# A change to a kernel

A Trainium2 kernel in raw Bass. Each change is traced through the code before it is run; then its result is given, and at the end why.

## The inputs

From the reference program:

~~~python
kernel_name = 'mk_vit_tower_d1_tok_img2048_r4_e84625'
_drawn_inputs = setup_inputs
def setup_inputs(seed: int=0):
    np.random.seed(seed)
    _w = jnp.asarray
    def _rec_inputs():
        import jax
        import jax.numpy as jnp
        _rk = jax.random.key(seed)
        x = -0.00178296 + 0.498989 * jax.random.normal(jax.random.fold_in(_rk, 1), (32, 256, 64, 2), jnp.float32)
        return x
    x = _rec_inputs()
    def _L0_tok_setup():
        import jax, jax.numpy as jnp
        import numpy as np
        H, N, CCH, LLEN = (256, 64, 1, 512)
        key = jax.random.key(seed)
        k1, k2 = jax.random.split(key, 2)
        log_dt = jax.random.uniform(k1, (H,), jnp.float32, float(np.log(0.001)), float(np.log(0.1)))
        C = 0.5 * jax.random.normal(k2, (CCH, H, N, 2), jnp.float32)
        log_w_real = jnp.full((H, N), float(np.log(0.5)), jnp.float32)
        w_imag = jnp.broadcast_to(np.pi * jnp.arange(N, dtype=jnp.float32), (H, N)) + jnp.zeros((H, N), jnp.float32)
        return {'C': C, 'log_dt': log_dt, 'log_w_real': log_w_real, 'w_imag': w_imag, 'L': LLEN}
    _L0_tok_all = _L0_tok_setup()
    _L0_tok_in = {k: v for k, v in _L0_tok_all.items() if k in ('log_dt', 'log_w_real', 'w_imag')}
    del _L0_tok_all
    def _L0_attn_setup():
        import jax, jax.numpy as jnp
        import numpy as np
        key = jax.random.key(seed)
        B, C, N = (8, 64, 512)
        x = jax.random.normal(key, (B, C, N), dtype=jnp.float32)
        return {'x': x}
    _L0_attn_all = _L0_attn_setup()
    _L0_attn_in = {k: v for k, v in _L0_attn_all.items() if k in ()}
    del _L0_attn_all
    def _L0_ffn_setup():
        import jax, jax.numpy as jnp
        import numpy as np
        B, S, D, E, FF, TOPK = (4, 512, 512, 8, 128, 2)
        key = jax.random.key(seed)
        k0, k1, k2, k3, k4 = jax.random.split(key, 5)
        x = jax.random.normal(k0, (B, S, D), dtype=jnp.float32)
        router_w = jax.random.normal(k1, (E, D), dtype=jnp.float32) * 0.02
        w1 = jax.random.normal(k2, (E, D, FF), dtype=jnp.float32) * 0.02
        w2 = jax.random.normal(k3, (E, FF, D), dtype=jnp.float32) * 0.02
        w3 = jax.random.normal(k4, (E, D, FF), dtype=jnp.float32) * 0.02
        return {'x': x, 'router_w': router_w, 'w1': w1, 'w2': w2, 'w3': w3}
    _L0_ffn_all = _L0_ffn_setup()
    _L0_ffn_in = {k: v for k, v in _L0_ffn_all.items() if k in ('router_w', 'w1', 'w2', 'w3')}
    del _L0_ffn_all
    return {'x': x, 'L0_tok_log_dt': _L0_tok_in['log_dt'], 'L0_tok_log_w_real': _L0_tok_in['log_w_real'], 'L0_tok_w_imag': _L0_tok_in['w_imag'], 'L0_ffn_router_w': _L0_ffn_in['router_w'], 'L0_ffn_w1': _L0_ffn_in['w1'], 'L0_ffn_w2': _L0_ffn_in['w2'], 'L0_ffn_w3': _L0_ffn_in['w3']}
def setup_inputs(seed=0):
    import zlib
    import numpy as np
    out = dict(_drawn_inputs(seed))
    spreads = {'L0_tok_log_w_real': (-0.6931471824645996, 0.2)}
    factors = {'L0_ffn_router_w': 3.686, 'L0_ffn_w1': 3.312, 'L0_ffn_w2': 3.242, 'L0_ffn_w3': 3.251}
    for name, (base, spread) in spreads.items():
        noise = np.random.default_rng([zlib.crc32(name.encode()), seed]).standard_normal(out[name].shape)
        drawn = base * np.exp(spread * noise) if base else spread * noise
        out[name] = jnp.asarray(drawn.astype(out[name].dtype))
    for name, factor in factors.items():
        out[name] = (out[name] * factor).astype(out[name].dtype)
    return out
~~~

## The kernel

This version passes the check below. Parts that the changes do not touch are left out, as marked.

~~~python
import math
import concourse.bass as bass
from concourse import mybir
from contextlib import ExitStack
F32 = mybir.dt.float32
BF16 = mybir.dt.bfloat16
F16 = mybir.dt.float16
I32 = mybir.dt.int32
U32 = mybir.dt.uint32
ALU = mybir.AluOpType
ACT = mybir.ActivationFunctionType
AX_X = mybir.AxisListType.X
P = 128
FINE = 128
FINE_LO = 16
EPS = 1e-5
DMA = 16
TURN = 6.2831850
HALF_TURN = 3.1415925
ROUND = 12582912.0
LOG2E = 1.0 / math.log(2.0)
TWO_PI = 2.0 * math.pi
LN2_PARTS = (0.693359375, math.log(2.0) - 0.693359375)
TWO_PI_PARTS = (6.28125, 1.9340515136718750e-3, TWO_PI - 6.28125 - 1.9340515136718750e-3)
TAYLOR = [1.0 / math.factorial(k) for k in range(7, 0, -1)]
HALVINGS = 6
EXPM1_LOW = -32.0
FIRST_UPS = 2
GROUP = 8
class Chain:
    def __init__(self, engine, semaphore, start=0):
        self.engine, self.semaphore, self.start, self.count = engine, semaphore, start, 0
    def step(self, instruction, held=None):
        self.count += 1
        instruction.then_inc(self.semaphore, 1)
        self.engine.wait_ge(self.semaphore, self.start + self.count)
        if held is not None:
            self.engine.sem_inc(held, 1)
def transpose(nc, out, in_, ident, start=True, stop=True):
    return nc.tensor.matmul(out, in_, ident, is_transpose=True, start=start, stop=stop, skip_group_check=True)
def load_c(sp, D, T, g, p, c_here):
    N = D["w_imag"].shape[0]
    for half in range(2):
        for exchanged in range(2):
            sp.dma_start(T["c"][p][half * N:(half + 1) * N, exchanged, :, :],
                         D["c"][half ^ exchanged, :, bass.ds(g * GROUP, GROUP), :]).then_inc(c_here[p], DMA)
def build_tables(nc, D, T, sem, c_here):
    H = D["log_dt"].shape[0]
    N = D["w_imag"].shape[0]
    M = T["coarse_b"].shape[1] + 1
    POWERS = [a0 for a0 in range(FINE_LO)] + [FINE_LO * a1 for a1 in range(FINE // FINE_LO)] \
        + [FINE * m for m in range(1, M)]
    HI0 = FINE_LO
    CO0 = HI0 + FINE // FINE_LO
    ALL = len(POWERS)
    LO_HALF = FINE_LO // 2
    def by_power(table):
        return T[table][:].rearrange("p h a -> p a h")
    log_dt_here = sem("log_dt_here")
    inputs_here = sem("inputs_here")
    consts_set = sem("consts_set")
    pool_chain = sem("pool_chain")
    v_chain = sem("v_chain")
    re_ready = sem("re_ready")
    angle_ready = sem("angle_ready")
    decay_ready = sem("decay_ready")
    lo_turns = sem("lo_turns")
    hi_turns = sem("hi_turns")
    sines_ready = sem("sines_ready")
    waves_ready = sem("waves_ready")
    abs_ready = sem("abs_ready")
    v_known = sem("v_known")
    sin_v_ready = sem("sin_v_ready")
    hi_scaled = sem("hi_scaled")
    with nc.Block() as block:
        @block.sync
        def _(sp):
            sp.dma_start(T["logs"][:, 0:H],
                         D["log_dt"].rearrange("(a h) -> a h", a=1).to_broadcast([P, H])).then_inc(log_dt_here, DMA)
            for half in range(2):
                rows = slice(half * N, (half + 1) * N)
                sp.dma_start(T["w_imag"][rows, :], D["w_imag"][:, :]).then_inc(inputs_here, DMA)
                sp.dma_start(T["decay"][rows, :], D["log_w_real"][:, :]).then_inc(inputs_here, DMA)
            sp.dma_start(T["router_t"][:], D["router_t"].rearrange("(k p) e -> p k e", p=P)).then_inc(inputs_here, DMA)
            for g in range(2):
                load_c(sp, D, T, g, g, c_here)
        @block.gpsimd
        def _(pool):
            G = nc.gpsimd
            chain = Chain(pool, pool_chain)
            chain.step(G.memset(T["ident"][:], 0.0))
            chain.step(G.affine_select(out=T["ident"][:], in_=T["ident"][:], compare_op=ALU.not_equal, fill=1.0,
                                       base=0, pattern=[[-1, P]], channel_multiplier=1))
            chain.step(G.iota(T["ids_int"][:], pattern=[[1, T["expert_ids"].shape[1]]], base=0, channel_multiplier=0))
            G.tensor_copy(T["ident_b"][:], T["ident"][:]).then_inc(consts_set, 1)
            G.tensor_copy(T["ident16"][:], T["ident"][:]).then_inc(consts_set, 1)
            pool.wait_ge(inputs_here, 5 * DMA)
            rest = T["router_t"][:]
            for part in range(3):
                now = T["router_parts"][:, :, part, :]
                chain.step(G.tensor_copy(now, rest))
                if part < 2:
                    chain.step(G.tensor_tensor(rest, rest, now, ALU.subtract))
            G.tensor_copy(T["expert_ids"][:], T["ids_int"][:]).then_inc(consts_set, 1)
            G.memset(T["minus_half"][:], -0.5).then_inc(consts_set, 1)
            G.memset(T["quarter"][:], 0.5 * HALF_TURN).then_inc(consts_set, 1)
            pool.wait_ge(waves_ready, 1)
            hi = slice(HI0, CO0)
            G.tensor_tensor(T["cosine"][:, hi, :], T["cosine"][:, hi, :], T["size"][:, hi, :], ALU.mult)
            G.tensor_tensor(T["frac"][:, hi, :], T["frac"][:, hi, :], T["size"][:, hi, :], ALU.mult).then_inc(hi_scaled, 1)
            co = slice(CO0, ALL)
            G.tensor_tensor(T["coarse_a"], T["cosine"][:, co, :], T["size"][:, co, :], ALU.mult)
            G.tensor_tensor(T["coarse_b"][:], T["frac"][:, co, :], T["size"][:, co, :], ALU.mult)
            def low_cosines(some):
                G.tensor_tensor(by_power("lo_cos")[:, some, :], T["cosine"][:, some, :], T["size"][:, some, :], ALU.mult)
            pool.wait_ge(waves_ready, 2)
            low_cosines(slice(0, LO_HALF))
            pool.wait_ge(hi_scaled, 1)
            pool.wait_ge(v_known, 1)
            for to, v in (("sin_vi", "vi"), ("sin_vr", "vr")):
                G.tensor_tensor(T[to], T["frac"][:, hi, :], T[v][:].unsqueeze(1).to_broadcast([P, CO0 - HI0, H]), ALU.mult)\
                    .then_inc(sin_v_ready, 1)
            low_cosines(slice(LO_HALF, FINE_LO))
        @block.vector
        def _(dve):
            V = nc.vector
            step = Chain(dve, v_chain).step
            def horner(q, r):
                step(V.tensor_scalar(q, r, TAYLOR[0], None, ALU.mult))
                for c in TAYLOR[1:]:
                    step(V.scalar_tensor_tensor(out=q, in0=q, scalar=c, in1=r, op0=ALU.add, op1=ALU.mult))
            V.memset(T["signed_turn"][0:N, :], -TURN).then_inc(consts_set, 1)
            V.memset(T["signed_turn"][N:P, :], TURN).then_inc(consts_set, 1)
            dve.wait_ge(log_dt_here, DMA)
            x, k, r, dt, ki = (T[n][:] for n in ("logs", "k", "r", "dt", "ki"))
# ... lines 136 to 149 left out
            step(V.scalar_tensor_tensor(out=rad, in0=k, scalar=-TWO_PI_PARTS[0], in1=im, op0=ALU.mult, op1=ALU.add))
            for part in TWO_PI_PARTS[1:]:
                step(V.scalar_tensor_tensor(out=rad, in0=k, scalar=-part, in1=rad, op0=ALU.mult, op1=ALU.add))
            step(V.tensor_scalar(turns, rad, 1.0 / TWO_PI, None, ALU.mult))
            dve.wait_ge(decay_ready, 1)
            step(V.scalar_tensor_tensor(out=re, in0=decay, scalar=-1.0, in1=dt, op0=ALU.mult, op1=ALU.mult))
            V.sem_inc(re_ready, 1)
            step(V.tensor_scalar(rad, rad, HALF_TURN, -HALF_TURN, ALU.min, ALU.max))
            V.sem_inc(angle_ready, 1)
            for first, end, done in ((HI0, ALL, hi_turns), (0, HI0, lo_turns)):
                for i in range(first, end):
                    last = V.tensor_scalar(T["whole"][:, i, :], turns, float(POWERS[i]), ROUND, ALU.mult, ALU.add)
                step(last)
                step(V.tensor_scalar(T["whole"][:, first:end, :], T["whole"][:, first:end, :], ROUND, None, ALU.subtract))
                for i in range(first, end):
                    last = V.scalar_tensor_tensor(out=T["frac"][:, i, :], in0=turns, scalar=float(POWERS[i]),
                                                  in1=T["whole"][:, i, :], op0=ALU.mult, op1=ALU.subtract)
                last.then_inc(done, 1)
            y, e = T["y"][:], T["e"][:]
            step(V.tensor_scalar(y, re, EXPM1_LOW, 0.5 ** HALVINGS, ALU.max, ALU.mult))
            horner(e, y)
            for _ in range(HALVINGS):
                step(V.scalar_tensor_tensor(out=e, in0=e, scalar=2.0, in1=e, op0=ALU.add, op1=ALU.mult))
            dve.wait_ge(sines_ready, 1)
            s, sh, er, ei = (T[n][:] for n in ("s", "sh", "er", "ei"))
            step(V.tensor_tensor(sh, sh, sh, ALU.mult))
            step(V.scalar_tensor_tensor(out=er, in0=e, scalar=1.0, in1=sh, op0=ALU.add, op1=ALU.mult))
            step(V.scalar_tensor_tensor(out=er, in0=er, scalar=-2.0, in1=e, op0=ALU.mult, op1=ALU.add))
# ... lines 178 to 181 left out
            step(V.tensor_tensor(d, d, t, ALU.add))
            step(V.reciprocal(d, d))
            step(V.tensor_tensor(gr, ei, wi, ALU.mult))
            step(V.tensor_tensor(t, er, decay, ALU.mult))
            step(V.tensor_tensor(gr, gr, t, ALU.subtract))
            step(V.tensor_tensor(gi, ei, decay, ALU.mult))
            step(V.tensor_tensor(t, er, wi, ALU.mult))
            step(V.tensor_tensor(gi, gi, t, ALU.add))
            lo, hi = slice(0, N), slice(N, P)
            vr, vi = T["vr"], T["vi"]
            step(V.scalar_tensor_tensor(out=vr[lo, :], in0=gr[lo, :], scalar=2.0, in1=d[lo, :], op0=ALU.mult, op1=ALU.mult))
            step(V.scalar_tensor_tensor(out=vi[lo, :], in0=gi[lo, :], scalar=-2.0, in1=d[lo, :], op0=ALU.mult, op1=ALU.mult))
            step(V.scalar_tensor_tensor(out=vr[hi, :], in0=gi[hi, :], scalar=2.0, in1=d[hi, :], op0=ALU.mult, op1=ALU.mult))
            step(V.scalar_tensor_tensor(out=vi[hi, :], in0=gr[hi, :], scalar=2.0, in1=d[hi, :], op0=ALU.mult, op1=ALU.mult))
            V.sem_inc(v_known, 1)
            dve.wait_ge(waves_ready, 2)
            step(V.tensor_tensor(by_power("lo_sin"), T["frac"][:, 0:HI0, :], T["size"][:, 0:HI0, :], ALU.mult))
            dve.wait_ge(hi_scaled, 1)
            co = T["cosine"][:, HI0:CO0, :]
            for to, v in (("hi_a", vr), ("hi_b", vi)):
                step(V.tensor_tensor(T[to], co, v[:].unsqueeze(1).to_broadcast([P, CO0 - HI0, H]), ALU.mult))
            dve.wait_ge(sin_v_ready, 1)
            V.tensor_tensor(T["hi_a"], T["hi_a"], T["sin_vi"], ALU.subtract)
            dve.wait_ge(sin_v_ready, 2)
            V.scalar_tensor_tensor(out=T["hi_b"], in0=T["hi_b"], scalar=-1.0, in1=T["sin_vr"],
                                   op0=ALU.mult, op1=ALU.subtract)
        @block.scalar
        def _(act):
            S = nc.scalar
            act.wait_ge(inputs_here, 5 * DMA)
            S.activation(T["decay"][:], T["decay"][:], ACT.Exp).then_inc(decay_ready, 1)
            act.wait_ge(re_ready, 1)
            for i in range(ALL):
                S.activation(T["size"][:, i, :], T["re"][:], ACT.Exp, scale=float(POWERS[i]))
            act.wait_ge(angle_ready, 1)
            S.activation(T["s"][:], T["rad"][:], ACT.Sin)
            S.activation(T["sh"][:], T["rad"][:], ACT.Sin, scale=0.5).then_inc(sines_ready, 1)
            act.wait_ge(consts_set, 7)
            for n, (turns, part) in enumerate(((hi_turns, slice(HI0, ALL)), (lo_turns, slice(0, HI0)))):
                act.wait_ge(turns, 1)
                S.activation(T["cosine"][:, part, :], T["frac"][:, part, :], ACT.Abs).then_inc(abs_ready, 1)
                act.wait_ge(abs_ready, n + 1)
                S.activation(T["frac"][:, part.start:min(part.stop, CO0), :], T["frac"][:, part.start:min(part.stop, CO0), :], ACT.Sin, scale=TURN)
                if n == 0:
                    S.activation(T["frac"][:, CO0:ALL, :], T["frac"][:, CO0:ALL, :], ACT.Sin,
                                 scale=T["signed_turn"][:, 0:1])
                S.activation(T["cosine"][:, part, :], T["cosine"][:, part, :], ACT.Sin, scale=-TURN,
                             bias=T["quarter"][:, 0:1]).then_inc(waves_ready, 1)
def mix_tokens(nc, D, T, W, PS, sem, c_here):
    H = D["log_dt"].shape[0]
    N = D["w_imag"].shape[0]
    M = T["coarse_b"].shape[1] + 1
    B = D["c"].shape[3]
    GROUPS = H // GROUP
    HALF = GROUP // 2
    A1 = FINE // FINE_LO
    ROWS = 2 * A1 + M - 1
# ... lines 239 to 248 left out
    def c_count(g, p):
        return (g - p) * 2 * DMA + 4 * DMA
    def low(table, q):
        return T[table][:, bass.ds(q * HALF, HALF), :].unsqueeze(2).to_broadcast([P, HALF, A1, FINE_LO])
    def kept_high(q):
        return T["hi_b"][:, :, bass.ds(q * HALF, HALF)].rearrange("p a h -> p h a")\
            .unsqueeze(3).to_broadcast([P, HALF, A1, FINE_LO])
    def stage(p):
        return W["stage"][p][:, 0:ROWS * GROUP].rearrange("p (a h) -> p a h", a=ROWS)
    def staged_high(p, first, s):
        return stage(p)[:, first:first + A1, s * HALF:(s + 1) * HALF].rearrange("p a h -> p h a")\
            .unsqueeze(3).to_broadcast([P, HALF, A1, FINE_LO])
    def staged_coarse(p):
        return stage(p)[:, 2 * A1:ROWS, :].unsqueeze(3).to_broadcast([P, M - 1, GROUP, B])
    def kept_coarse(g):
        return T["coarse_b"][:, :, bass.ds(g * GROUP, GROUP)].unsqueeze(3).to_broadcast([P, M - 1, GROUP, B])
    def over_steps(c):
        return c.unsqueeze(1).to_broadcast([P, M - 1, GROUP, B])
    turned = W["turned"][:, 0:(M - 1) * GROUP * B].rearrange("p (m h b) -> p m h b", m=M - 1, h=GROUP)
    with nc.Block() as block:
        @block.sync
        def _(sp):
            with sp.Fori(1, GROUPS // 2) as i:
                for p in range(2):
                    for readers in (p_first, p_part_ready, c_copied):
                        sp.wait_ge(readers, 2 * i + p - 1)
                    load_c(sp, D, T, 2 * i + p, p, c_here)
        @block.gpsimd
        def _(pool):
            G = nc.gpsimd
            def p_part(g, p, first):
                pool.wait_ge(c_here[p], c_count(g, p))
                if not first:
                    pool.wait_ge(p_ready, g)
                G.tensor_tensor(W["p_part"][:], kept_coarse(g), over_steps(T["c"][p][:, 1, :, :]), ALU.mult)\
                    .then_inc(p_part_ready, 1)
            def q_part(g, first):
                if not first:
                    pool.wait_ge(products_ready, 2 * g - 1)
                G.tensor_tensor(W["q_part"][0][:], kept_high(2 * g), low("lo_sin", 2 * g), ALU.mult)\
                    .then_inc(q_part_ready, 1)
            p_part(0, 0, True)
            q_part(0, True)
            p_part(1, 1, False)
            q_part(1, False)
            p_part(2, 0, False)
            with pool.Fori(1, GROUPS // 2 - 1) as i:
                for p in range(2):
                    q_part(2 * i + p, False)
                    p_part(2 * i + p + 1, 1 - p, False)
            q_part(GROUPS - 2, False)
            p_part(GROUPS - 1, 1, False)
            q_part(GROUPS - 1, False)
        @block.scalar
        def _(act):
            S = nc.scalar
            def put_stage(g, p, first):
                if not first:
                    act.wait_ge(q_part_too, g - 1)
                S.activation(stage(p), T["high"][:, :, bass.ds(g * GROUP, GROUP)], ACT.Copy).then_inc(staged, 1)
            def copy_c(g, p, first):
                act.wait_ge(c_here[p], c_count(g, p))
                if not first:
                    act.wait_ge(products_ready, 2 * (g - 1))
                S.activation(W["p"][p][:, 0, :, :], T["c"][p][:, 0, :, :], ACT.Copy).then_inc(c_copied, 1)
            def store(g, p):
                for s in range(2):
                    q = 2 * g + s
                    act.wait_ge(products_ready, q + 1)
                    S.activation(T["h_t"][:, :, :, bass.ds(q * HALF, HALF)].rearrange("a b m h -> a h m b"),
                                 PS[2 * p + s][:].rearrange("a (h m b) -> a h m b", h=HALF, m=M), ACT.Copy)\
                        .then_inc(products_stored, 1)
            put_stage(0, 0, True)
            put_stage(1, 1, True)
            copy_c(0, 0, True)
            copy_c(1, 1, True)
            with act.Fori(0, GROUPS // 2 - 1) as i:
                for p in range(2):
                    put_stage(2 * i + p + 2, p, False)
                    store(2 * i + p, p)
                    copy_c(2 * i + p + 2, p, False)
            store(GROUPS - 2, 0)
            store(GROUPS - 1, 1)
        @block.vector
        def _(dve):
            V = nc.vector
            def p_start(g, p):
                dve.wait_ge(c_here[p], c_count(g, p))
                dve.wait_ge(staged, g + 1)
                if not (isinstance(g, int) and g == 0):
                    dve.wait_ge(p_ready, g)
                V.tensor_tensor(turned, staged_coarse(p), over_steps(T["c"][p][:, 0, :, :]), ALU.mult)\
                    .then_inc(p_first, 1)
            def group(g, p, first, last):
                def q_start(s):
                    q = 2 * g + s
                    if not first:
                        dve.wait_ge(products_ready, q - 1)
                    V.tensor_tensor(W["q"][s][:], staged_high(p, 0, s), low("lo_cos", q), ALU.mult).then_inc(q_ready, 1)
                def q_part(s):
                    q = 2 * g + s
                    V.tensor_tensor(W["q_part"][s][:], staged_high(p, A1, s), low("lo_sin", q), ALU.mult)\
                        .then_inc(q_part_too, 1)
                def p_end():
                    dve.wait_ge(p_part_ready, g + 1)
                    dve.wait_ge(p_first, g + 1)
                    if not first:
                        dve.wait_ge(products_ready, 2 * g - 2)
                    V.tensor_tensor(W["p"][p][:, 1:M, :, :], turned, W["p_part"][:], ALU.add).then_inc(p_ready, 1)
                p_end()
                q_start(0)
                q_start(1)
                q_part(1)
                if not last:
                    p_start(g + 1, 1 - p)
            p_start(0, 0)
            group(0, 0, True, False)
            group(1, 1, False, False)
            with dve.Fori(1, GROUPS // 2 - 1) as i:
                for p in range(2):
                    group(2 * i + p, p, False, False)
            group(GROUPS - 2, 0, False, False)
            group(GROUPS - 1, 1, False, True)
        @block.tensor
        def _(pe):
            def group(g, p, first):
                pe.wait_ge(c_copied, g + 1)
                pe.wait_ge(p_ready, g + 1)
                for s in range(2):
                    q = 2 * g + s
                    pe.wait_ge(q_ready, q + 1)
                    pe.wait_ge((q_part_ready, q_part_too)[s], g + 1)
                    if not first:
                        pe.wait_ge(products_stored, q - 3)
                    for h in range(HALF):
                        for term in ("q", "q_part"):
                            last = nc.tensor.matmul(PS[2 * p + s][:, h * P:(h + 1) * P],
                                                    W[term][s][:, h, :, :].rearrange("p a1 a0 -> p (a1 a0)"),
                                                    W["p"][p][:, :, s * HALF + h, :],
                                                    start=(term == "q"), stop=(term == "q_part"))
                    last.then_inc(products_ready, 1)
            group(0, 0, True)
            group(1, 1, True)
            with pe.Fori(1, GROUPS // 2) as i:
                for p in range(2):
                    group(2 * i + p, p, False)
def tower(nc, D, T, W, PS, sem, out):
    B = D["c"].shape[3]
    E = D["w1"].shape[0]
    L = D["w1"].shape[1]
    M = L // FINE
    HC = D["log_dt"].shape[0] // P
    LC = L // P
    HALF = E // 2
    A, F, G_BANK, O_BANK = PS[0:2], PS[2:6], PS[6], PS[7]
# ... lines 404 to 448 left out
    def row(b, c):
        return W["rows"][:, bass.ds(b, 1), c, :].rearrange("p o l -> p (o l)")
    def run(engine, step):
        def at(t):
            have = lambda b: b if 0 <= b < B else None
            step(have(t), have(t - 1), have(t - 2), have(t + 1))
# ... lines 455 to 460 left out
    with nc.Block() as block:
        @block.sync
        def _(sp):
            def step(t, u, v, a):
                if a is not None and not (isinstance(a, int) and a == 0):
                    sp.wait_ge(x_turned, HC * a)
                    sp.dma_start(W["h"][:], T["h_t"][:, bass.ds(a, 1), :, :].rearrange("a o m h -> a (o m) h"))\
                        .then_inc(h_here, DMA)
                for b, c in ((v, 0), (v, 1)):
                    if b is not None:
                        sp.wait_ge(result_ready, HC * b + c + 1)
                        sp.dma_start(out[bass.ds(b, 1), c * P:(c + 1) * P, :].rearrange("o p l -> (o p) l"),
                                     row(b, c)).then_inc(stored, DMA)
            run(sp, step)
            sp.wait_ge(stored, DMA * HC * B)
        @block.gpsimd
        def _(pool):
            G = nc.gpsimd
            ups = [(half, w, name, e) for half in range(2) for w, name in enumerate(("w1", "w3")) for e in range(HALF)]
            def load_ups(some):
                for half, w, name, e in some:
                    pool.dma_start(W["up"][:, :, half, w, e * P:(e + 1) * P],
                                   D[name][half * HALF + e, :, :].rearrange("(k p) f -> p k f", p=P))\
                        .then_inc(weights_here, DMA)
            load_ups(ups[:FIRST_UPS])
            def step(t, u, v, a):
                def norm(b, n, c):
                    count = HC * b + c + 1
                    scale = W["scale"][:, n, c:c + 1]
                    pool.wait_ge(moments_ready[n], count)
                    pool.sem_inc(pool_held, 1)
                    G.tensor_scalar(scale, W["moments"][:, n, c, 1:2], EPS, None, ALU.add).then_inc(scale_ready[n], 1)
                    pool.wait_ge(scale_ready[n], 2 * count - 1)
                    G.tensor_tensor(scale, scale, T["minus_half"][:], ALU.pow).then_inc(scale_ready[n], 1)
                    pool.wait_ge(scale_ready[n], 2 * count)
                    pool.sem_inc(pool_held, 1)
                    G.tensor_scalar(W["shift"][:, n, c:c + 1], W["moments"][:, n, c, 0:1], -1.0, scale,
                                    ALU.mult, ALU.mult).then_inc(norm_ready[n], 1)
                if a is not None:
                    for c in range(HC):
                        norm(a, 0, c)
                    for c in range(HC):
                        pool.wait_ge(x_hi_ready, HC * a + c + 1)
                        G.tensor_tensor(W["x_lo"][:, c, :], W["whole"][:, c, :], W["x_hi"][:, c, :], ALU.subtract)\
                            .then_inc(x_lo_ready, 1)
                    if isinstance(a, int) and a == 0:
                        load_ups(ups[FIRST_UPS:])
                        pool.dma_start(W["down"][:], D["w2"].rearrange("e f d -> f e d")).then_inc(weights_here, DMA)
                if t is not None:
                    for c in range(HC):
                        norm(t, 1, c)
                    for c in range(HC):
                        pool.wait_ge(y_hi_ready, HC * t + c + 1)
                        G.tensor_tensor(W["y_lo"][:, c, :], W["whole"][:, c, :], W["y_hi"][:, c, :], ALU.subtract)\
                            .then_inc(y_lo_ready, 1)
            run(pool, step)
        @block.tensor
        def _(pe):
            mm = nc.tensor.matmul
            ident, ident16, ident_b = T["ident"][:], T["ident16"][:], T["ident_b"][:]
            def step(t, u, v, a):
# ... lines 522 to 536 left out
                def turn_probs(i):
                    pe.wait_ge(probs_ready, LC * t + i + 1)
                    if 1 <= i <= 2:
                        pe.wait_ge(p_lo_ready, LC * t + i)
                    for j in range(LC):
                        last = transpose(nc, A[i // 3][:, j * P:(j + 1) * P], W["probs"][:, i, j * P:(j + 1) * P],
                                         ident, start=(j == 0), stop=(j == LC - 1))
                    last.then_inc(probs_turned, 1)
# ... lines 545 to 600 left out
                def up(c, half):
                    if isinstance(u, int) and u == 0:
                        pe.wait_ge(weights_here, DMA * (2 * E + 1))
                        if c == 1:
                            pe.wait_ge(hidden_ready, half + 1)
                    else:
                        pe.wait_ge(hidden_ready, 4 * u + 2 * c + half - 1)
                    for w in range(2):
                        for k in range(LC):
# ... lines 610 to 680 left out
        def _(act):
            S = nc.scalar
            def step(t, u, v, a):
                def exp(i):
                    act.wait_ge(max_ready, LC * t + i + 1)
                    S.activation(W["probs"][:, i, :], A[min(i, 1)][:], ACT.Exp, bias=W["neg_max"][:, i:i + 1],
                                 accum_out=W["row_sum"][:, i:i + 1]).then_inc(exp_ready, 1)
                def copy_yt():
                    act.wait_ge(y_turned, HC * u + 2)
                    S.activation(W["yt"][:, 1, :, :, :], turned16.rearrange("l (n k t) -> l n k t", n=2, k=LC), ACT.Copy)\
                        .then_inc(yt_act, 1)
                def probs_hi(i):
                    act.wait_ge(probs_turned, LC * t + i + 1)
                    S.activation(W["p_hi"][:, :, i * P:(i + 1) * P],
                                 A[i // 3][:].rearrange("j (k i) -> j k i", k=LC), ACT.Copy).then_inc(p_hi_ready, 1)
                def silu(c, half):
                    act.wait_ge(up_ready, 4 * u + 2 * c + half + 1)
                    S.activation(W["silu"][:, half, :], F[2 * half][:], ACT.Silu).then_inc(silu_ready, 1)
                def keep_h(c):
                    act.wait_ge(moments_ready[0], HC * a + c + 1)
                    if isinstance(a, int) and a == 0:
                        act.wait_ge(x_turned, HC)
                    S.activation(row(a, c), A[c][:], ACT.Copy)
                def normalise(n, b, c, source, hi, ready):
                    act.wait_ge(norm_ready[n], HC * b + c + 1)
                    for to in ("whole", hi):
                        last = S.activation(W[to][:, c, :], source, ACT.Identity, bias=W["shift"][:, n, c:c + 1],
                                            scale=W["scale"][:, n, c:c + 1])
                    last.then_inc(ready, 1)
                def gap_exp():
                    act.wait_ge(gap_ready, u + 1)
                    S.activation(W["gap_exp"][:], W["gap"][:], ACT.Exp).then_inc(gap_exp_ready, 1)
                def copy_xt_lo():
                    act.wait_ge(x_lo_turned, a + 1)
                    S.activation(W["xt_lo"][:], A[1][:].bitcast(F16).rearrange("j (c k n) -> j c k n", c=HC, k=LC),
                                 ACT.Copy).then_inc(xt_lo_ready, 1)
                def warm_exp():
                    S.activation(W["warm"][:], T["minus_half"][:], ACT.Exp)
# ... lines 719 to 756 left out
        def _(dve):
            V = nc.vector
            GATE_STEPS = 8
            def step(t, u, v, a):
# ... lines 761 to 771 left out
                def row_max(i):
                    dve.wait_ge(scores_ready, LC * t + i + 1)
                    V.tensor_reduce(W["neg_max"][:, i:i + 1], A[min(i, 1)][:], AX_X, ALU.max, negate=True)\
                        .then_inc(max_ready, 1)
                def divide(i):
                    dve.wait_ge(exp_ready, LC * t + i + 1)
                    V.reciprocal(W["row_inv"][:, i:i + 1], W["row_sum"][:, i:i + 1]).then_inc(att_chain, 1)
                    dve.wait_ge(att_chain, LC * t + i + 1)
                    V.tensor_scalar(W["probs"][:, i, :], W["probs"][:, i, :], W["row_inv"][:, i:i + 1], None, ALU.mult)\
                        .then_inc(probs_ready, 1)
                def probs_lo(i):
                    dve.wait_ge(p_hi_ready, LC * t + i + 1)
                    cols = slice(i * P, (i + 1) * P)
                    V.tensor_tensor(W["p_lo"][:, :, cols], A[i // 3][:].rearrange("j (k i) -> j k i", k=LC),
                                    W["p_hi"][:, :, cols], ALU.subtract).then_inc(p_lo_ready, 1)
                def copy_yt():
                    dve.wait_ge(y_turned, HC * u + 1)
                    V.tensor_copy(W["yt"][:, 0, :, :, :], turned16.rearrange("l (n k t) -> l n k t", n=2, k=LC))\
                        .then_inc(yt_dve, 1)
                def top_two():
                    dve.wait_ge(router_ready, u + 1)
                    V.tensor_reduce(W["logits"][:], O_BANK[:, 0:HC * 3 * E].rearrange("n (c s e) -> n c e s", c=HC, s=3),
                                    AX_X, ALU.add).then_inc(router_read, 1)
                    dve.wait_ge(router_read, u + 1)
                    dve.sem_inc(dve_held, 1)
                    V.max(W["top"][:, 0, :], W["logits"][:, 0, :])
                    gates.step(V.max(W["top"][:, 1, :], W["logits"][:, 1, :]))
                    V.tensor_tensor(W["gap"][:], W["top"][:, :, 1], W["top"][:, :, 0], ALU.subtract).then_inc(gap_ready, 1)
                def top_places():
                    V.max_index(W["index"][:, 0, :], W["top"][:, 0, :], W["logits"][:, 0, :])
                    gates.step(V.max_index(W["index"][:, 1, :], W["top"][:, 1, :], W["logits"][:, 1, :]))
                    gates.step(V.tensor_copy(W["index_f"][:], W["index"][:, :, 0:2]))
                def gate():
# ... lines 805 to 813 left out
                    gates.step(V.tensor_tensor(W["gates"][:], W["picked"][:, 0, :, :], W["picked"][:, 1, :, :], ALU.add))
                def hidden(b, c, half):
                    dve.wait_ge(silu_ready, 4 * b + 2 * c + half + 1)
                    for e in range(HALF):
                        last = V.scalar_tensor_tensor(
# ... lines 819 to 822 left out
                def copy_hidden(b, c):
                    dve.wait_ge(hidden_turned, HC * b + c + 1)
                    V.tensor_copy(W["hidden_t"][:, c, :, :], turned_b.rearrange("f (e n) -> f e n", e=E))\
                        .then_inc(hidden_t_ready, 1)
                def add_context(c):
                    dve.wait_ge(context_ready, HC * t + c + 1)
                    V.tensor_tensor(row(t, c), A[c][:], row(t, c), ALU.add).then_inc(h2_ready, 1)
                def result(b, c):
                    dve.wait_ge(down_ready, HC * b + c + 1)
                    V.tensor_tensor(row(b, c), O_BANK[:], row(b, c), ALU.add).then_inc(result_ready, 1)
                def copy_xt_hi():
                    dve.wait_ge(x_hi_turned, a + 1)
                    V.tensor_copy(W["xt_hi"][:], A[0][:].bitcast(F16).rearrange("j (c k n) -> j c k n", c=HC, k=LC))\
                        .then_inc(xt_hi_ready, 1)
# ... lines 837 to 893 left out
def build(nc, D, out):
    B, H, L = out.shape
    N = D["w_imag"].shape[0]
    E, LD, FF = D["w1"].shape
    M = L // FINE
    HC, LC = H // P, L // P
    assert 2 * N == P and FF == P and LD == L and M * B == P
    with ExitStack() as ctx:
        def sem(name):
            return ctx.enter_context(nc.semaphore(name))
        def tiles(stack, shapes):
            return {n: stack.enter_context(nc.sbuf_tensor(n, shape, dt)) for n, (shape, dt) in shapes.items()}
        T = tiles(ctx, {
            "h_t": ([P, B, M, H], F32),
            "router_t": ([P, LC, E], F32), "router_parts": ([P, LC, 3, E], BF16),
            "ident": ([P, P], F32), "ident_b": ([P, P], BF16), "ident16": ([P, P], F16),
            "expert_ids": ([P, E], F32), "minus_half": ([P, 1], F32),
        })
        with ExitStack() as token_stack:
            HI = FINE // FINE_LO
            T.update(tiles(token_stack, {
                "lo_cos": ([P, H, FINE_LO], F32), "lo_sin": ([P, H, FINE_LO], F32),
                "high": ([P, 2 * HI + M - 1, H], F32), "coarse_b": ([P, M - 1, H], F32), "quarter": ([P, 1], F32),
                "signed_turn": ([P, 1], F32),
            }))
            T["hi_a"] = T["high"][:, 0:HI, :]
            T["hi_b"] = T["high"][:, HI:2 * HI, :]
            T["coarse_a"] = T["high"][:, 2 * HI:2 * HI + M - 1, :]
            T["c"] = [token_stack.enter_context(nc.sbuf_tensor(f"c_{p}", [P, 2, GROUP, B], F32)) for p in range(2)]
            c_here = [sem(f"c_here{p}") for p in range(2)]
            flat = T["h_t"][:].rearrange("a b m h -> a (b m h)")
            at = 0
            S = dict(T)
            for n in ("logs", "k", "r", "dt", "ki", "w_imag", "decay", "re", "im", "rad", "turns", "y", "e", "s", "sh",
                      "er", "ei", "d", "t", "gr", "gi", "vr", "vi"):
                S[n] = flat[:, at:at + H]
                at += H
            powers = FINE_LO + HI + M - 1
            for n in ("whole", "frac", "size"):
                S[n] = flat[:, at:at + powers * H].rearrange("p (a h) -> p a h", a=powers)
                at += powers * H
            for n in ("sin_vi", "sin_vr"):
                S[n] = flat[:, at:at + HI * H].rearrange("p (a h) -> p a h", a=HI)
                at += HI * H
            S["cosine"] = S["whole"]
            S["ki"] = S["ki"].bitcast(I32)
            S["ids_int"] = flat[:, at:at + E].bitcast(I32)
            build_tables(nc, D, S, sem, c_here)
            with ExitStack() as work_stack:
                W = {n: [work_stack.enter_context(nc.sbuf_tensor(f"{n}_{p}", shape, F32)) for p in range(2)]
                     for n, shape in (("q", [P, GROUP // 2, HI, FINE_LO]), ("q_part", [P, GROUP // 2, HI, FINE_LO]),
                                      ("p", [P, M, GROUP, B]))}
                W["p_part"] = work_stack.enter_context(nc.sbuf_tensor("p_part", [P, M - 1, GROUP, B], F32))
                with ExitStack() as mix_psum:
                    PS = [mix_psum.enter_context(nc.psum_tensor(f"mix{i}", [P, 512], F32)) for i in range(4)]
                    W["stage"] = [mix_psum.enter_context(nc.psum_tensor(f"stage{i}", [P, 512], F32)) for i in range(2)]
                    W["turned"] = mix_psum.enter_context(nc.psum_tensor("turned", [P, 1024], F32))
                    mix_tokens(nc, D, T, W, PS, sem, c_here)
        PS = [ctx.enter_context(nc.psum_tensor(f"bank{i}", [P, 512], F32)) for i in range(8)]
        with ExitStack() as tower_stack:
            W = tiles(tower_stack, {
# ... lines 955 to 970 left out
_OUT = (32, 256, 512)
def kernel(**inputs):
# ... lines 973 to 987 left out
    D = {n: nc.dram_tensor(f"in_{n}", a.shape, _mybir.dt.from_np(a.dtype), kind="ExternalInput").ap()
         for n, a in laid.items()}
    out = nc.dram_tensor("out_0", _OUT, _mybir.dt.float32, kind="ExternalOutput").ap()
# ... lines 991 to 994 left out
~~~

## The check

Each version is built for the chip and then run in the instruction-level simulator with its race detector on. The run must end, and the outputs must be finite and agree with the reference within bounds. A version can fail by a data race, a semaphore race, a deadlock, NaN or inf, wrong values, a read of memory that it has not written, or a refusal by the build. The simulator fills memory that was never written with NaN and refuses most reads of bytes that still belong to an earlier tile. The race detector takes semaphore waits and drains, with what follows from them, as order. Queue order serves between TensorE's matmuls and transposes, except in the row-tile case below; on another engine it does not order a compute instruction's write after an earlier compute instruction's read, whatever the distance. It also counts as data races, when nothing orders them, two engines on one PSUM bank and 32-partition quadrant, reads included; two matmuls from different row tiles of one tiling mode into one bank and quadrant; and two Pool instructions in which different Q7 cores both read or both write the same 16 partitions, the cores being counted from each operand's start partition. A wait on an engine's compute instruction covers its earlier compute instructions. Most reads of SBUF or PSUM bytes last written under another tensor's name are refused, padding included.

## Change 1, to the kernel above

~~~diff
--- before.py
+++ after.py
@@ -48,12 +48,13 @@
     H = D["log_dt"].shape[0]
     N = D["w_imag"].shape[0]
     M = T["coarse_b"].shape[1] + 1
-    POWERS = [a0 for a0 in range(FINE_LO)] + [FINE_LO * a1 for a1 in range(FINE // FINE_LO)] \
+    DOUBLINGS = (FINE // FINE_LO).bit_length() - 1
+    POWERS = [a0 for a0 in range(FINE_LO)] + [FINE_LO << j for j in range(DOUBLINGS)] \
         + [FINE * m for m in range(1, M)]
     HI0 = FINE_LO
-    CO0 = HI0 + FINE // FINE_LO
+    CO0 = HI0 + DOUBLINGS
     ALL = len(POWERS)
-    LO_HALF = FINE_LO // 2
+    LO_HALVES = (slice(1, FINE_LO // 2), slice(FINE_LO // 2, FINE_LO))
     def by_power(table):
         return T[table][:].rearrange("p h a -> p a h")
     log_dt_here = sem("log_dt_here")
@@ -66,12 +67,14 @@
     decay_ready = sem("decay_ready")
     lo_turns = sem("lo_turns")
     hi_turns = sem("hi_turns")
+    lo_whole = sem("lo_whole")
     sines_ready = sem("sines_ready")
-    waves_ready = sem("waves_ready")
+    hi_cos_ready = sem("hi_cos_ready")
+    hi_sin_ready = sem("hi_sin_ready")
+    lo_cos_ready = sem("lo_cos_ready")
+    lo_sin_ready = sem("lo_sin_ready")
     abs_ready = sem("abs_ready")
-    v_known = sem("v_known")
-    sin_v_ready = sem("sin_v_ready")
-    hi_scaled = sem("hi_scaled")
+    first_quarter = sem("first_quarter")
     with nc.Block() as block:
         @block.sync
         def _(sp):
@@ -104,23 +107,15 @@
             G.tensor_copy(T["expert_ids"][:], T["ids_int"][:]).then_inc(consts_set, 1)
             G.memset(T["minus_half"][:], -0.5).then_inc(consts_set, 1)
             G.memset(T["quarter"][:], 0.5 * HALF_TURN).then_inc(consts_set, 1)
-            pool.wait_ge(waves_ready, 1)
-            hi = slice(HI0, CO0)
-            G.tensor_tensor(T["cosine"][:, hi, :], T["cosine"][:, hi, :], T["size"][:, hi, :], ALU.mult)
-            G.tensor_tensor(T["frac"][:, hi, :], T["frac"][:, hi, :], T["size"][:, hi, :], ALU.mult).then_inc(hi_scaled, 1)
+            G.memset(T["round"][:], ROUND).then_inc(consts_set, 1)
+            G.memset(by_power("lo_cos")[:, 0, :], 1.0)
+            G.memset(by_power("lo_sin")[:, 0, :], 0.0)
+            for n, some in enumerate(LO_HALVES):
+                pool.wait_ge(lo_cos_ready, n + 1)
+                G.tensor_tensor(by_power("lo_cos")[:, some, :], T["cosine"][:, some, :], T["size"][:, some, :], ALU.mult)
             co = slice(CO0, ALL)
             G.tensor_tensor(T["coarse_a"], T["cosine"][:, co, :], T["size"][:, co, :], ALU.mult)
             G.tensor_tensor(T["coarse_b"][:], T["frac"][:, co, :], T["size"][:, co, :], ALU.mult)
-            def low_cosines(some):
-                G.tensor_tensor(by_power("lo_cos")[:, some, :], T["cosine"][:, some, :], T["size"][:, some, :], ALU.mult)
-            pool.wait_ge(waves_ready, 2)
-            low_cosines(slice(0, LO_HALF))
-            pool.wait_ge(hi_scaled, 1)
-            pool.wait_ge(v_known, 1)
-            for to, v in (("sin_vi", "vi"), ("sin_vr", "vr")):
-                G.tensor_tensor(T[to], T["frac"][:, hi, :], T[v][:].unsqueeze(1).to_broadcast([P, CO0 - HI0, H]), ALU.mult)\
-                    .then_inc(sin_v_ready, 1)
-            low_cosines(slice(LO_HALF, FINE_LO))
         @block.vector
         def _(dve):
             V = nc.vector
@@ -156,15 +151,16 @@
             V.sem_inc(re_ready, 1)
             step(V.tensor_scalar(rad, rad, HALF_TURN, -HALF_TURN, ALU.min, ALU.max))
             V.sem_inc(angle_ready, 1)
-            for first, end, done in ((HI0, ALL, hi_turns), (0, HI0, lo_turns)):
-                for i in range(first, end):
-                    last = V.tensor_scalar(T["whole"][:, i, :], turns, float(POWERS[i]), ROUND, ALU.mult, ALU.add)
-                step(last)
-                step(V.tensor_scalar(T["whole"][:, first:end, :], T["whole"][:, first:end, :], ROUND, None, ALU.subtract))
-                for i in range(first, end):
+            def fractions(some, done):
+                step(V.tensor_scalar(T["whole"][:, some, :], T["whole"][:, some, :], ROUND, None, ALU.subtract))
+                for i in range(some.start, some.stop):
                     last = V.scalar_tensor_tensor(out=T["frac"][:, i, :], in0=turns, scalar=float(POWERS[i]),
                                                   in1=T["whole"][:, i, :], op0=ALU.mult, op1=ALU.subtract)
                 last.then_inc(done, 1)
+            for i in range(HI0, ALL):
+                last = V.tensor_scalar(T["whole"][:, i, :], turns, float(POWERS[i]), ROUND, ALU.mult, ALU.add)
+            step(last)
+            fractions(slice(HI0, ALL), hi_turns)
             y, e = T["y"][:], T["e"][:]
             step(V.tensor_scalar(y, re, EXPM1_LOW, 0.5 ** HALVINGS, ALU.max, ALU.mult))
             horner(e, y)
@@ -188,45 +184,72 @@
             step(V.tensor_tensor(t, er, wi, ALU.mult))
             step(V.tensor_tensor(gi, gi, t, ALU.add))
             lo, hi = slice(0, N), slice(N, P)
-            vr, vi = T["vr"], T["vi"]
-            step(V.scalar_tensor_tensor(out=vr[lo, :], in0=gr[lo, :], scalar=2.0, in1=d[lo, :], op0=ALU.mult, op1=ALU.mult))
-            step(V.scalar_tensor_tensor(out=vi[lo, :], in0=gi[lo, :], scalar=-2.0, in1=d[lo, :], op0=ALU.mult, op1=ALU.mult))
-            step(V.scalar_tensor_tensor(out=vr[hi, :], in0=gi[hi, :], scalar=2.0, in1=d[hi, :], op0=ALU.mult, op1=ALU.mult))
-            step(V.scalar_tensor_tensor(out=vi[hi, :], in0=gr[hi, :], scalar=2.0, in1=d[hi, :], op0=ALU.mult, op1=ALU.mult))
-            V.sem_inc(v_known, 1)
-            dve.wait_ge(waves_ready, 2)
-            step(V.tensor_tensor(by_power("lo_sin"), T["frac"][:, 0:HI0, :], T["size"][:, 0:HI0, :], ALU.mult))
-            dve.wait_ge(hi_scaled, 1)
-            co = T["cosine"][:, HI0:CO0, :]
-            for to, v in (("hi_a", vr), ("hi_b", vi)):
-                step(V.tensor_tensor(T[to], co, v[:].unsqueeze(1).to_broadcast([P, CO0 - HI0, H]), ALU.mult))
-            dve.wait_ge(sin_v_ready, 1)
-            V.tensor_tensor(T["hi_a"], T["hi_a"], T["sin_vi"], ALU.subtract)
-            dve.wait_ge(sin_v_ready, 2)
-            V.scalar_tensor_tensor(out=T["hi_b"], in0=T["hi_b"], scalar=-1.0, in1=T["sin_vr"],
-                                   op0=ALU.mult, op1=ALU.subtract)
+            xa, xb = T["x_re"], T["x_im"]
+            step(V.scalar_tensor_tensor(out=xa[lo, 0, :], in0=gr[lo, :], scalar=2.0, in1=d[lo, :], op0=ALU.mult, op1=ALU.mult))
+            step(V.scalar_tensor_tensor(out=xb[lo, 0, :], in0=gi[lo, :], scalar=2.0, in1=d[lo, :], op0=ALU.mult, op1=ALU.mult))
+            step(V.scalar_tensor_tensor(out=xa[hi, 0, :], in0=gi[hi, :], scalar=2.0, in1=d[hi, :], op0=ALU.mult, op1=ALU.mult))
+            step(V.scalar_tensor_tensor(out=xb[hi, 0, :], in0=gr[hi, :], scalar=-2.0, in1=d[hi, :], op0=ALU.mult, op1=ALU.mult))
+            for n, some in enumerate(LO_HALVES):
+                dve.wait_ge(lo_whole, n + 1)
+                fractions(some, lo_turns)
+            twos = slice(HI0, CO0)
+            dve.wait_ge(hi_cos_ready, 1)
+            step(V.tensor_tensor(T["turn_cos"], T["cosine"][:, twos, :], T["size"][:, twos, :], ALU.mult))
+            dve.wait_ge(hi_sin_ready, 1)
+            step(V.tensor_tensor(T["turn_sin"], T["frac"][:, twos, :], T["size"][:, twos, :], ALU.mult))
+            for j in range(DOUBLINGS):
+                k = 1 << j
+                cos = T["turn_cos"][:, j:j + 1, :].to_broadcast([P, k, H])
+                sin = T["turn_sin"][:, j:j + 1, :].to_broadcast([P, k, H])
+                was, now = slice(0, k), slice(k, 2 * k)
+                more_re, more_im = T["more_re"][:, was, :], T["more_im"][:, was, :]
+                step(V.tensor_tensor(xa[:, now, :], xa[:, was, :], cos, ALU.mult))
+                step(V.tensor_tensor(more_re, xb[:, was, :], sin, ALU.mult))
+                step(V.tensor_tensor(xb[:, now, :], xb[:, was, :], cos, ALU.mult))
+                step(V.tensor_tensor(more_im, xa[:, was, :], sin, ALU.mult))
+                last = j == DOUBLINGS - 1
+                to_re, to_im = (T["hi_a"], T["hi_b"]) if last else (xa, xb)
+                step(V.tensor_tensor(to_re[:, now, :], xa[:, now, :], more_re, ALU.add))
+                step(V.tensor_tensor(to_im[:, now, :], xb[:, now, :], more_im, ALU.subtract))
+                if j == DOUBLINGS - 2:
+                    V.sem_inc(first_quarter, 1)
+            for n, some in enumerate(LO_HALVES):
+                dve.wait_ge(lo_sin_ready, n + 1)
+                V.tensor_tensor(by_power("lo_sin")[:, some, :], T["frac"][:, some, :], T["size"][:, some, :], ALU.mult)
         @block.scalar
         def _(act):
             S = nc.scalar
             act.wait_ge(inputs_here, 5 * DMA)
             S.activation(T["decay"][:], T["decay"][:], ACT.Exp).then_inc(decay_ready, 1)
             act.wait_ge(re_ready, 1)
-            for i in range(ALL):
+            for i in range(1, ALL):
                 S.activation(T["size"][:, i, :], T["re"][:], ACT.Exp, scale=float(POWERS[i]))
             act.wait_ge(angle_ready, 1)
             S.activation(T["s"][:], T["rad"][:], ACT.Sin)
             S.activation(T["sh"][:], T["rad"][:], ACT.Sin, scale=0.5).then_inc(sines_ready, 1)
-            act.wait_ge(consts_set, 7)
-            for n, (turns, part) in enumerate(((hi_turns, slice(HI0, ALL)), (lo_turns, slice(0, HI0)))):
-                act.wait_ge(turns, 1)
-                S.activation(T["cosine"][:, part, :], T["frac"][:, part, :], ACT.Abs).then_inc(abs_ready, 1)
+            act.wait_ge(consts_set, 8)
+            for some in LO_HALVES:
+                for i in range(some.start, some.stop):
+                    last = S.activation(T["whole"][:, i, :], T["turns"], ACT.Identity, scale=float(POWERS[i]),
+                                        bias=T["round"][:, 0:1])
+                last.then_inc(lo_whole, 1)
+            waves = [(hi_turns, 1, slice(HI0, ALL), hi_cos_ready, hi_sin_ready)] \
+                + [(lo_turns, n + 1, some, lo_cos_ready, lo_sin_ready) for n, some in enumerate(LO_HALVES)]
+            for n, (turns, count, some, cos_ready, sin_ready) in enumerate(waves):
+                act.wait_ge(turns, count)
+                S.activation(T["cosine"][:, some, :], T["frac"][:, some, :], ACT.Abs).then_inc(abs_ready, 1)
                 act.wait_ge(abs_ready, n + 1)
-                S.activation(T["frac"][:, part.start:min(part.stop, CO0), :], T["frac"][:, part.start:min(part.stop, CO0), :], ACT.Sin, scale=TURN)
                 if n == 0:
                     S.activation(T["frac"][:, CO0:ALL, :], T["frac"][:, CO0:ALL, :], ACT.Sin,
                                  scale=T["signed_turn"][:, 0:1])
-                S.activation(T["cosine"][:, part, :], T["cosine"][:, part, :], ACT.Sin, scale=-TURN,
-                             bias=T["quarter"][:, 0:1]).then_inc(waves_ready, 1)
+                S.activation(T["cosine"][:, some, :], T["cosine"][:, some, :], ACT.Sin, scale=-TURN,
+                             bias=T["quarter"][:, 0:1]).then_inc(cos_ready, 1)
+                plain = slice(some.start, CO0 if n == 0 else some.stop)
+                S.activation(T["frac"][:, plain, :], T["frac"][:, plain, :], ACT.Sin, scale=TURN).then_inc(sin_ready, 1)
+            act.wait_ge(first_quarter, 1)
+            quarter = slice(0, 1 << (DOUBLINGS - 1))
+            for to, x in (("hi_a", "x_re"), ("hi_b", "x_im")):
+                S.activation(T[to][:, quarter, :], T[x][:, quarter, :], ACT.Copy)
 def mix_tokens(nc, D, T, W, PS, sem, c_here):
     H = D["log_dt"].shape[0]
     N = D["w_imag"].shape[0]
@@ -914,7 +937,7 @@
             T.update(tiles(token_stack, {
                 "lo_cos": ([P, H, FINE_LO], F32), "lo_sin": ([P, H, FINE_LO], F32),
                 "high": ([P, 2 * HI + M - 1, H], F32), "coarse_b": ([P, M - 1, H], F32), "quarter": ([P, 1], F32),
-                "signed_turn": ([P, 1], F32),
+                "signed_turn": ([P, 1], F32), "round": ([P, 1], F32),
             }))
             T["hi_a"] = T["high"][:, 0:HI, :]
             T["hi_b"] = T["high"][:, HI:2 * HI, :]
@@ -925,20 +948,22 @@
             at = 0
             S = dict(T)
             for n in ("logs", "k", "r", "dt", "ki", "w_imag", "decay", "re", "im", "rad", "turns", "y", "e", "s", "sh",
-                      "er", "ei", "d", "t", "gr", "gi", "vr", "vi"):
+                      "er", "ei", "d", "t", "gr", "gi"):
                 S[n] = flat[:, at:at + H]
                 at += H
-            powers = FINE_LO + HI + M - 1
-            for n in ("whole", "frac", "size"):
-                S[n] = flat[:, at:at + powers * H].rearrange("p (a h) -> p a h", a=powers)
-                at += powers * H
-            for n in ("sin_vi", "sin_vr"):
-                S[n] = flat[:, at:at + HI * H].rearrange("p (a h) -> p a h", a=HI)
-                at += HI * H
+            doublings = HI.bit_length() - 1
+            powers = FINE_LO + doublings + M - 1
+            for n, rows in (("whole", powers), ("frac", powers), ("size", powers), ("turn_cos", doublings),
+                            ("turn_sin", doublings), ("more_re", HI // 2), ("more_im", HI // 2)):
+                S[n] = flat[:, at:at + rows * H].rearrange("p (a h) -> p a h", a=rows)
+                at += rows * H
             S["cosine"] = S["whole"]
             S["ki"] = S["ki"].bitcast(I32)
             S["ids_int"] = flat[:, at:at + E].bitcast(I32)
-            build_tables(nc, D, S, sem, c_here)
+            with ExitStack() as table_psum:
+                for n in ("x_re", "x_im"):
+                    S[n] = table_psum.enter_context(nc.psum_tensor(n, [P, HI, H], F32))
+                build_tables(nc, D, S, sem, c_here)
             with ExitStack() as work_stack:
                 W = {n: [work_stack.enter_context(nc.sbuf_tensor(f"{n}_{p}", shape, F32)) for p in range(2)]
                      for n, shape in (("q", [P, GROUP // 2, HI, FINE_LO]), ("q_part", [P, GROUP // 2, HI, FINE_LO]),
~~~

### Trace

1. The hunks in the diff's order.
 - `POWERS`, `DOUBLINGS`, `CO0`, `LO_HALVES`: the eight high powers become `FINE_LO << j`, and the low rows split into `slice(1, 8)` and `slice(8, 16)`.
 - Semaphores: `lo_whole`, `hi_cos_ready`, `hi_sin_ready`, `lo_cos_ready`, `lo_sin_ready`, `first_quarter` come in; `waves_ready`, `v_known`, `sin_v_ready`, `hi_scaled` go.
 - Pool: sets `round` and row 0 of `lo_cos`/`lo_sin`, multiplies the low cosines and the coarse tables; its high scaling goes.
 - Vector, first part: helper `fractions`, with only the high rows done at once.
 - Vector, second part: `x_re`/`x_im` seeded, low fractions, `turn_cos`/`turn_sin`, the doubling loop, `lo_sin`.
 - Scalar: `size` from row 1, low `whole` rows by `Identity`, three waves, copies of `quarter` out of `x_re`/`x_im`.
 - `build`: `round` in SBUF, scratch laid out again in `h_t`, two PSUM tensors `[P, HI, H]`.

2. Shapes. L = 512 gives M = 4, and H = 256. `FINE // FINE_LO` is 8, `8 .bit_length() - 1` is 3, so DOUBLINGS = 3, HI0 = 16, CO0 = 19, ALL = 22. `build` forms `doublings` = 3 and `powers` = 16 + 3 + 3 = 22, which agrees. B = 32 from `M * B == P`.

3. Does the scratch fit in `h_t`? Rows of 256 floats: 21 single names, 66 for `whole`/`frac`/`size`, 6 for the turns, 8 for the two `more` tables, 101 in all, plus 8 words of `ids_int`. `h_t` holds 32 × 4 = 128 such rows. It fits. PSUM: each of `x_re` and `x_im` takes 8 × 1 KiB = 8 KiB per partition, four banks, so the two fill all eight. No other PSUM tensor is entered at that point, and `table_psum` closes before `mix_psum` opens.

4. Is the doubling algebra right? The old code had hi_a = vr·cos − vi·sin and hi_b = −vi·cos − vr·sin. The new seed stores xb = −vi: low half `scalar=2.0` where −2.0 stood, high half −2.0 where 2.0 stood. Then xa' = xa·cos + xb·sin and xb' = xb·cos − xa·sin, the same values. Trips: j = 0, k = 1, power 16, row 1 from row 0; j = 1, k = 2, power 32, rows 2–3; j = 2, k = 4, power 64, rows 4–7. Row a1 has turned by 16·a1, as before.

5. Operand legality. The PSUM page of the Trainium skill gives a VectorE instruction one tensor input from PSUM. `xa[:, was, :]` pairs with SBUF `cos` or `sin`, and `xa[:, now, :]` with SBUF `more_re`; seeds read SBUF only. All PSUM outputs are F32. Each doubling instruction is a `step` with a wait, so the vector engine's own reads after writes are ordered.

6. Are unwritten bytes read? `size` row 0, `whole` row 0 and `frac` row 0 are no longer written. Uses of `size` start at row 1 through `LO_HALVES`, and Pool writes row 0 of `lo_cos` and `lo_sin` as 1.0 and 0.0, the right values for power 0. Rows 0 and 1–15 are disjoint between Pool's memset and the Vector engine's `lo_sin`. `turns` is stepped before `angle_ready`, which Scalar has waited for before its `Identity` rows.

7. Does `consts_set` reach 8? Two ident copies, `expert_ids`, `minus_half`, `quarter`, `round` and two `signed_turn` memsets make 8. That count is met without dependence on Scalar beyond `decay`.

8. The waves. Scalar posts `lo_whole` 1 and 2; Vector waits n + 1, subtracts in place, writes `frac`, posts `lo_turns` 1 and 2. Scalar waits those before `Abs` overwrites `whole` as `cosine`. `abs_ready` is awaited at 1, 2, 3 before `frac` is overwritten by its sine. The high wave needs only `hi_turns`, posted before Vector waits on `sines_ready`, so no cycle forms: Scalar's `lo_whole` comes before its wait on `hi_turns`, and Vector's low fractions need only `lo_whole`. Pool's coarse products follow `lo_cos_ready` 2, later on Scalar than the high sine and cosine, and a wait covers earlier ones. Each semaphore has a single incrementing engine and a rising count.

9. The two new readers of `x_re` and `x_im`. Vector does, at j = 1:
 `if j == DOUBLINGS - 2: V.sem_inc(first_quarter, 1)`
 after stepped instructions, so rows 0–3 have landed. Scalar then does
 `act.wait_ge(first_quarter, 1)` and `S.activation(T[to][:, quarter, :], T[x][:, quarter, :], ACT.Copy)`
 with `quarter` = `slice(0, 4)`. The values read are final, and the SBUF targets `hi_a`/`hi_b` rows 0–3 are disjoint from Vector's rows 4–7. Is the bank free, though?

10. Banks. A row is 256 × 4 = 1 KiB, two rows to a 2 KiB bank, so Scalar reads the first two banks of `x_re` and then the first two of `x_im`, on all 128 partitions. After the increment Vector enters j = 2 with `was` = `slice(0, 4)`:
 `step(V.tensor_tensor(xa[:, now, :], xa[:, was, :], cos, ALU.mult))`
 followed by `xb[:, was, :]` × `sin`, `xb[:, was, :]` × `cos` and `xa[:, was, :]` × `sin`. These read the same banks, in all four quadrants. The PSUM page of the Trainium skill says two engines on one bank and quadrant collide, reads against reads included, and the check counts that as a data race.

11. Could a wait separate them? Vector's waits in j = 2 are all on its own `v_chain`; nothing there waits for Scalar's copies, which post no semaphore at all. In the other direction Scalar's only wait after the waves is `first_quarter`, met before j = 2 begins. Vector's later waits on `lo_sin_ready` stand for Scalar work before the copies and come after j = 2. Scalar may still be in its low waves when j = 2 runs, which could hide the overlap in time, but that is no order. The pair is unordered in both directions.

12. Remaining places. `mix_tokens` opens new blocks and PSUM tensors, with the same `high`, `lo_cos`, `lo_sin` and `coarse_b` as inputs. The bodies left out are not touched by the diff, apart from the unprinted lines that set up `re`, `decay` and `d`, which no change depends on anew.

13. Weighing. Arithmetic, semaphore counts, space and first writers all close. One fault stands: Scalar's copies of rows 0–3 share PSUM banks with Vector's four reads in the last doubling, and no wait orders them. The forecast is a data race reported as a PSUM bank conflict between those two engines on `x_re` or `x_im`.

Verdict before the run: it fails with a data race (chance of passing: 4 in 100).

### Result

The version failed with a data race.

~~~text
PsumBankConflict: PSUM bank conflict (core 0): DVE READ(x_re) and the earlier Activation READ(x_re) both use PSUM bank 0, partitions 0-31, and nothing orders them: the earlier instruction is Activation instruction #50 and engine DVE is only synchronized with Activation instructions through #43.
Prior Instruction I-368 : ACT Activation wait:S[first_quarter]>=1 out=[dt.float32@high_set:[[4864, 128], [1, 1024]]] in=[dt.float32@x_re_set:[[2048, 128], [1, 1024]], 0, 1, 0] func=ActivationFunctionType.Copy 
Current Instruction I-290 : DVE TensorTensor out=[dt.float32@x_re_set+1024:[[2048, 128], [1, 1024]]] in=[dt.float32@x_re_set:[[2048, 128], [1, 1024]], dt.float32@h_t_set+22784:[[32768, 128], [0, 4], [1, 256]]] op=AluOpType.mult  update:S[v_chain]++1
~~~

## Trying a fix

Steps 10 and 11 found this. I-368 is Scalar's first `quarter` copy; I-290 is the `j = 2` product `xa[:, was, :]` times `cos`, on bank 0. DVE knows Activation only through #43, not #50. Posting `first_quarter` after the last doubling needs no new semaphore.

~~~diff
--- before.py
+++ after.py
@@ -212,5 +212,5 @@
                 step(V.tensor_tensor(to_re[:, now, :], xa[:, now, :], more_re, ALU.add))
                 step(V.tensor_tensor(to_im[:, now, :], xb[:, now, :], more_im, ALU.subtract))
-                if j == DOUBLINGS - 2:
+                if last:
                     V.sem_inc(first_quarter, 1)
             for n, some in enumerate(LO_HALVES):
~~~

Every vector access to `x_re` and `x_im` is a waited `step` before the moved increment, and the later `lo_sin` products use SBUF only, so both copies have the banks to themselves. Rows 0 to 3 keep their values through `j = 2`. No cycle forms: Scalar posts both `lo_sin_ready` counts before waiting on `first_quarter`. The remaining risk is a fault hidden behind the first, such as values outside the bounds. Chance of passing: 90 in 100.

The patched version passed the check.

The run confirms the moved increment in the simulator; the patched version was not run on a chip. It cures the fault and gives up the overlap of Scalar's copies with the last doubling. It orders a little more than needed: the final `ALU.add` and `ALU.subtract` touch rows 4–7, in other banks, so the increment could follow the `more_im` product, a place no run tested.

## Why change 1 failed

The deciding rule is that two engines may not use one bank and 32-partition quadrant when nothing orders them, reads included, so finished rows are not yet free to read. Before the change no table work touched PSUM: the high products were formed from scratch in `h_t`, where no such bank is shared.

A chip would be exposed too: the PSUM page says a ScalarE read and a VectorE read on one bank and quadrant raise `PSUM_COLLISION` and mostly return wrong data when they overlap in time. No run here shows whether they overlap in this kernel.

The trace in hindsight. The forecast was right. Step 10 decided it, with step 11 showing that no wait separates the pair; both hold, and the message names the first of the four reads listed there.

Four sentences elsewhere go too far. Step 7's "beyond `decay`" grants a dependence that is not there: none of the eight increments of `consts_set` waits for Scalar. Step 8's "Each semaphore has a single incrementing engine" holds for the wave semaphores it treats, not for `consts_set`, which Pool raises six times and Vector twice. Step 12's "apart from the unprinted lines" suggests that the diff touches some of the lines left out; it touches none of them. Step 12 also has `mix_tokens` open the PSUM tensors; `build` enters them under `mix_psum` and passes them in.

The result leaves step 11's doubt about timing open: the checker reports missing order, not a measured overlap. The patched version's pass supports steps 4 to 6 and the counts of steps 7 and 8 in the simulator. Step 12 touches lines left out, but the finding does not rest on them.

To carry over. When a change lets a second engine read finished PSUM rows early, check whether the first engine still reads or writes any row in the same 2 KiB bank and quadrant with no wait to order the two; final data and read-only sharing do not make it safe.
